# A change to a kernel

A Trainium2 kernel in Tile for eight cores. Each change is traced through the code before it is run; then its result is given, and at the end why.

## The reference

~~~python
import numpy as np
import jax
import jax.numpy as jnp
def _softmax(x, axis=-1):
    return jax.nn.softmax(x, axis=axis)
def _gelu(x):
    return jax.nn.gelu(x, approximate=True)
def _silu(x):
    return jax.nn.silu(x)
def _sigmoid(x):
    return jax.nn.sigmoid(x)
def _layernorm(x, axis=-1, eps=1e-05):
    m = jnp.mean(x, axis=axis, keepdims=True)
    v = jnp.var(x, axis=axis, keepdims=True)
    return (x - m) / jnp.sqrt(v + eps)
def _scatter_add(tgt, idx, src, axis=0):
    return tgt.at[idx].add(src)
def _segment_sum(src, seg, n):
    return jax.ops.segment_sum(src, seg, n)
kernel_name = 'mk_prb_d1_jaxref_r4_178fbd'
def setup_float32(seed: int=0):
    np.random.seed(seed)
    _w = jnp.asarray
    def _L0_attn_setup():
        import jax, jax.numpy as jnp
        import numpy as np
        B, T, DM = (4, 512, 256)
        H, DK, DV = (16, 64, 64)
        key = jax.random.key(0)
        ks = jax.random.split(key, 6)
        s = 0.02
        x = jax.random.normal(ks[0], (B, T, DM), dtype=jnp.float32)
        Wq = jax.random.normal(ks[1], (H, DM, DK), dtype=jnp.float32) * s
        Wk = jax.random.normal(ks[2], (H, DM, DK), dtype=jnp.float32) * s
        Wv = jax.random.normal(ks[3], (H, DM, DV), dtype=jnp.float32) * s
        Wo = jax.random.normal(ks[4], (H * DV, DM), dtype=jnp.float32) * s
        bo = jnp.zeros((DM,), dtype=jnp.float32)
        return {'x': x, 'Wq': Wq, 'Wk': Wk, 'Wv': Wv, 'Wo': Wo, 'bo': bo}
    _L0_attn_in = _L0_attn_setup()
    def _L0_ffn_setup():
        import jax, jax.numpy as jnp
        import numpy as np
        B, S, D = (2, 512, 256)
        I = 128
        E = 16
        TOP_K = 2
        def _mlp(x, wg, wu, wd):
            return jnp.einsum('bsi,id->bsd', jax.nn.silu(x @ wg) * (x @ wu), wd)
        key = jax.random.key(0)
        ks = jax.random.split(key, 10)
        sc_d = 1.0 / np.sqrt(D)
        sc_i = 1.0 / np.sqrt(I)
        return {'x': jax.random.normal(ks[0], (B, S, D), dtype=jnp.float32), 'gate_w': jax.random.normal(ks[1], (D, E), dtype=jnp.float32) * sc_d, 'gate_b': jnp.zeros((E,), dtype=jnp.float32), 'shared_wg': jax.random.normal(ks[2], (D, I), dtype=jnp.float32) * sc_d, 'shared_wu': jax.random.normal(ks[3], (D, I), dtype=jnp.float32) * sc_d, 'shared_wd': jax.random.normal(ks[4], (I, D), dtype=jnp.float32) * sc_i, 'experts_wg': jax.random.normal(ks[5], (E, D, I), dtype=jnp.float32) * sc_d, 'experts_wu': jax.random.normal(ks[6], (E, D, I), dtype=jnp.float32) * sc_d, 'experts_wd': jax.random.normal(ks[7], (E, I, D), dtype=jnp.float32) * sc_i}
    _L0_ffn_in = _L0_ffn_setup()
    _d = {'L0_attn_x': _L0_attn_in['x'], 'L0_attn_Wq': _L0_attn_in['Wq'], 'L0_attn_Wk': _L0_attn_in['Wk'], 'L0_attn_Wv': _L0_attn_in['Wv'], 'L0_attn_Wo': _L0_attn_in['Wo'], 'L0_attn_bo': _L0_attn_in['bo'], 'L0_ffn_gate_w': _L0_ffn_in['gate_w'], 'L0_ffn_gate_b': _L0_ffn_in['gate_b'], 'L0_ffn_shared_wg': _L0_ffn_in['shared_wg'], 'L0_ffn_shared_wu': _L0_ffn_in['shared_wu'], 'L0_ffn_shared_wd': _L0_ffn_in['shared_wd'], 'L0_ffn_experts_wg': _L0_ffn_in['experts_wg'], 'L0_ffn_experts_wu': _L0_ffn_in['experts_wu'], 'L0_ffn_experts_wd': _L0_ffn_in['experts_wd']}
    _x0 = _d['L0_attn_x']
    _d['L0_attn_x'] = jax.random.normal(jax.random.fold_in(jax.random.key(0), 1), (16, 512, 256), dtype=_x0.dtype)
    del _x0
    return _d
def reference_float32(L0_attn_x, L0_attn_Wq, L0_attn_Wk, L0_attn_Wv, L0_attn_Wo, L0_attn_bo, L0_ffn_gate_w, L0_ffn_gate_b, L0_ffn_shared_wg, L0_ffn_shared_wu, L0_ffn_shared_wd, L0_ffn_experts_wg, L0_ffn_experts_wu, L0_ffn_experts_wd):
    def _L0_attn_ref(x, Wq, Wk, Wv, Wo, bo):
        import jax, jax.numpy as jnp
        import numpy as np
        B, T, DM = (4, 512, 256)
        H, DK, DV = (16, 64, 64)
        Bx, Tx, _ = x.shape
        q = jnp.einsum('btd,hdk->bhtk', x, Wq)
        k = jnp.einsum('btd,hdk->bhtk', x, Wk)
        v = jnp.einsum('btd,hdv->bhtv', x, Wv)
        scale = k.shape[-1] ** (-0.5)
        wei = jnp.einsum('bhqk,bhsk->bhqs', q, k) * scale
        causal = jnp.tril(jnp.ones((Tx, Tx), dtype=bool))
        wei = jnp.where(causal, wei, -jnp.inf)
        wei = jax.nn.softmax(wei, axis=-1)
        out = jnp.einsum('bhqs,bhsv->bhqv', wei, v)
        out = out.transpose(0, 2, 1, 3).reshape(Bx, Tx, -1)
        out = out @ Wo + bo
        return out
    def _L0_ffn_ref(x, gate_w, gate_b, shared_wg, shared_wu, shared_wd, experts_wg, experts_wu, experts_wd):
        import jax, jax.numpy as jnp
        import numpy as np
        B, S, D = (2, 512, 256)
        I = 128
        E = 16
        TOP_K = 2
        def _mlp(x, wg, wu, wd):
            return jnp.einsum('bsi,id->bsd', jax.nn.silu(x @ wg) * (x @ wu), wd)
        router_logits = jax.nn.sigmoid(x @ gate_w + gate_b)
        expert_values, expert_indices = jax.lax.top_k(router_logits, k=TOP_K)
        expert_values = expert_values / jnp.sum(expert_values, axis=-1, keepdims=True)
        hg = jnp.einsum('bsd,edi->bsei', x, experts_wg)
        hu = jnp.einsum('bsd,edi->bsei', x, experts_wu)
        all_outputs = jnp.einsum('bsei,eid->bsed', jax.nn.silu(hg) * hu, experts_wd)
        selected = jnp.take_along_axis(all_outputs, expert_indices[..., None], axis=2)
        expert_weighted = jnp.sum(expert_values[..., None] * selected, axis=2)
        return x + _mlp(x, shared_wg, shared_wu, shared_wd) + expert_weighted
    x = L0_attn_x
    xn = _layernorm(x, axis=-1)
    x = x + _L0_attn_ref(xn, L0_attn_Wq, L0_attn_Wk, L0_attn_Wv, L0_attn_Wo, L0_attn_bo) + _L0_ffn_ref(xn, L0_ffn_gate_w, L0_ffn_gate_b, L0_ffn_shared_wg, L0_ffn_shared_wu, L0_ffn_shared_wd, L0_ffn_experts_wg, L0_ffn_experts_wu, L0_ffn_experts_wd)
    return x
_drawn_inputs = setup_float32
def setup_float32(seed=0):
    import zlib
    import numpy as np
    out = dict(_drawn_inputs(seed))
    spreads = {'L0_attn_bo': (0.0, 0.379), 'L0_ffn_gate_b': (0.0, 0.1)}
    factors = {'L0_attn_Wq': 8.0, 'L0_attn_Wk': 8.0, 'L0_attn_Wv': 5.061, 'L0_attn_Wo': 5.084}
    for name, (base, spread) in spreads.items():
        noise = np.random.default_rng([zlib.crc32(name.encode()), seed]).standard_normal(out[name].shape)
        drawn = base * np.exp(spread * noise) if base else spread * noise
        out[name] = jnp.asarray(drawn.astype(out[name].dtype))
    for name, factor in factors.items():
        out[name] = (out[name] * factor).astype(out[name].dtype)
    return out
def setup_inputs():
    return {k: jnp.asarray(v).astype(jnp.bfloat16) for k, v in setup_float32(0).items()}
def reference(**inputs):
    out = reference_float32(**{k: v.astype(jnp.float32) for k, v in inputs.items()})
    return jax.tree.map(lambda v: v.astype(jnp.bfloat16), out)
~~~

## The kernel

This version passes the check below.

~~~python
import contextlib
from concourse import bass, mybir
from concourse.libnrt import (
    PhysicalAddress,
    get_dma_mask_from_physical,
    logical_to_physical_core_id,
)
BF = mybir.dt.bfloat16
F32 = mybir.dt.float32
U32 = mybir.dt.uint32
I32 = mybir.dt.int32
ACTF = mybir.ActivationFunctionType
ALU = mybir.AluOpType
AX = mybir.AxisListType
ET = mybir.EngineType
_SH = ("core_a", "core_b", "hbm")
def input_shard_spec():
    return {"L0_attn_x": (_SH, None, None)}
def _mask_from(src_logical, dst_logical, node):
    s = logical_to_physical_core_id(src_logical, node, trn_type="TRN2")
    d = logical_to_physical_core_id(dst_logical, node, trn_type="TRN2")
    return get_dma_mask_from_physical(s, d), d
def kernel(tc, ins, outs):
    nc = tc.nc
    x_d = ins["L0_attn_x"]
    out_d = outs[0]
    pid = nc.sync.partition_id()
    NT = 8
    D = 256
    H = 16
    DK = 64
    E = 16
    I = 128
    NLOAD = 1
    RLO, RHI = 0.5, 1e25
    NM = 32
    PIECES = ((0, 2), (2, 2), (4, 1), (5, 1), (6, 1), (7, 1))
    with contextlib.ExitStack() as ctx:
        ent = ctx.enter_context
        const = ent(tc.sbuf_pool(name="const", bufs=1))
        big = ent(tc.sbuf_pool(name="big", bufs=1))
        wk = ent(tc.sbuf_pool(name="wk", bufs=2))
        ptp = ent(tc.sbuf_pool(name="ptp", bufs=4))
        ps_g = ent(tc.psum_pool(name="ps_g", bufs=8))
        scr_x = tc.dram_tile([NM * 128, D], BF, name="scr_x")
        scr_y = tc.dram_tile([NM * 128, D], BF, name="scr_y")
        x_sb = big.tile([128, NT, D], BF, name="x_sb")
        for b, j0, n in ((0, 0, 2), (0, 2, 2), (1, 0, 4)):
            nc.sync.dma_start(
                out=x_sb[:, 4 * b + j0 : 4 * b + j0 + n, :],
                in_=x_d[b, j0 * 128 : (j0 + n) * 128, :].rearrange("(j p) d -> p j d", p=128),
            )
        wq = big.tile([128, 2, H, DK], BF, name="wq")
        wkk = big.tile([128, 2, H, DK], BF, name="wkk")
        wv = big.tile([128, H, 2, DK], BF, name="wv")
        def wload(wt, nm, h0, h1):
            src = ins["L0_attn_" + nm][h0:h1, :, :].rearrange("h (p c) k -> p h c k", p=128)
            if nm == "Wv":
                nc.sync.dma_start(out=wt[:, h0:h1], in_=src)
            else:
                for c in range(2):
                    nc.sync.dma_start(out=wt[:, c, h0:h1], in_=src[:, :, c])
        wload(wkk, "Wk", 0, 8)
        wload(wq, "Wq", 0, 8)
        gw = const.tile([128, 2, E], BF, name="gw")
        nc.sync.dma_start(out=gw[:], in_=ins["L0_ffn_gate_w"][:, :].rearrange("(p c) e -> p c e", p=128))
        gb = const.tile([128, E], BF, name="gb")
        nc.sync.dma_start(out=gb[:], in_=ins["L0_ffn_gate_b"][None, :].to_broadcast([128, E]))
        wload(wv, "Wv", 0, 8)
        wload(wv, "Wv", 8, 16)
        wload(wkk, "Wk", 8, 16)
        wload(wq, "Wq", 8, 16)
        bo = const.tile([128, D], BF, name="bo")
        nc.sync.dma_start(out=bo[:], in_=ins["L0_attn_bo"][None, :].to_broadcast([128, D]))
        zt = const.tile([128, 2048], BF, name="zt")
        nc.vector.memset(zt[:], 0.0)
        for g in range(4):
            nc.sync.dma_start(out=scr_x[g * 1024 : (g + 1) * 1024, :].rearrange("(p j) d -> p (j d)", p=128), in_=zt[:])
        wg = big.tile([128, E + 1, 2, I], BF, name="wg")
        wu = big.tile([128, E + 1, 2, I], BF, name="wu")
        wd = big.tile([128, E + 1, D], BF, name="wd")
        for h in range(2):
            es = slice(8 * h, 8 * h + 8)
            nc.sync.dma_start(out=wg[:, es], in_=ins["L0_ffn_experts_wg"][es, :, :].rearrange("e (p c) i -> p e c i", p=128))
            nc.sync.dma_start(out=wu[:, es], in_=ins["L0_ffn_experts_wu"][es, :, :].rearrange("e (p c) i -> p e c i", p=128))
        nc.sync.dma_start(out=wg[:, E], in_=ins["L0_ffn_shared_wg"][:, :].rearrange("(p c) i -> p c i", p=128))
        nc.sync.dma_start(out=wu[:, E], in_=ins["L0_ffn_shared_wu"][:, :].rearrange("(p c) i -> p c i", p=128))
        nc.sync.dma_start(out=wd[:, E], in_=ins["L0_ffn_shared_wd"][:, :])
        nc.sync.dma_start(out=wd[:, 0:E], in_=ins["L0_ffn_experts_wd"][:, :, :].rearrange("e i d -> i e d"))
        wo = big.tile([128, 8, D], BF, name="wo")
        nc.sync.dma_start(out=wo[:], in_=ins["L0_attn_Wo"][:, :].rearrange("(c p) d -> p c d", p=128))
        warm = const.tile([128, 1], F32, name="warm")
        nc.vector.memset(warm[:], 1.0)
        epst = const.tile([128, 1], F32, name="epst")
        nc.vector.memset(epst[:], 1e-5)
        nc.scalar.activation(warm[:], warm[:], ACTF.Sqrt)
        ident = const.tile([128, 128], BF, name="ident")
        nc.gpsimd.memset(ident[:], 0.0)
        nc.gpsimd.affine_select(out=ident[:], in_=ident[:], compare_op=ALU.not_equal, fill=1.0, base=0, pattern=[[-1, 128]], channel_multiplier=1)
        iota16 = const.tile([128, E], F32, name="iota16")
        nc.gpsimd.iota(iota16[:], pattern=[[1, E]], base=0, channel_multiplier=0, allow_small_or_imprecise_dtypes=True)
        kthr = const.tile([128, 8], F32, name="kthr")
        nc.gpsimd.iota(kthr[:], pattern=[[128, 8]], base=0, channel_multiplier=0, allow_small_or_imprecise_dtypes=True)
        iotam = const.tile([128, 1], F32, name="iotam")
        nc.gpsimd.iota(iotam[:], pattern=[[0, 1]], base=0, channel_multiplier=1, allow_small_or_imprecise_dtypes=True)
        ones = const.tile([128, 128], BF, name="ones")
        nc.gpsimd.memset(ones[:], 1.0)
        onef = const.tile([128, E], F32, name="onef")
        nc.gpsimd.memset(onef[:], 1.0)
        tri = const.tile([128, 2, 128], BF, name="tri")
        nc.gpsimd.memset(tri[:], 1.0)
        nc.gpsimd.affine_select(out=tri[:], in_=tri[:], compare_op=ALU.is_ge, fill=0.0, base=0, pattern=[[0, 2], [1, 128]], channel_multiplier=-1)
        ltri = const.tile([128, 128], BF, name="ltri")
        nc.gpsimd.affine_select(out=ltri[:], in_=ones[:], compare_op=ALU.is_gt, fill=0.0, base=0, pattern=[[1, 128]], channel_multiplier=-1)
        vx = big.tile([128, NT, H, DK + 1], BF, name="vx")
        nc.gpsimd.memset(vx[:, :, :, DK : DK + 1], 1.0)
        for _ in range(52):
            wp = ps_g.tile([128, 128], F32, name="wp", tag="g")
            nc.tensor.matmul(wp[:], ident[:], ident[:])
        st = const.tile([128, NT, 6], F32, name="st")
        mv = const.tile([128, NT, 2], F32, name="mv")
        rstd = const.tile([128, NT], F32, name="rstd")
        xn = big.tile([128, NT, D], BF, name="xn")
        xnT = big.tile([128, 2, NT * 128], BF, name="xnT")
        def ln(b, after=None):
            for t in range(4 * b, 4 * b + 4):
                nc.vector.bn_stats(st[:, t, :], x_sb[:, t, :])
                nc.vector.bn_aggr(mv[:, t, :], st[:, t, :])
            sl = slice(4 * b, 4 * b + 4)
            nc.scalar.activation(rstd[:, sl], mv[:, sl, 1], ACTF.Sqrt, bias=epst[:])
            nc.vector.reciprocal(rstd[:, sl], rstd[:, sl])
            with tc.issue_after(after) if after else contextlib.nullcontext():
                for t in range(4 * b, 4 * b + 4):
                    nc.vector.tensor_scalar(xn[:, t, :], x_sb[:, t, :], mv[:, t, 0:1], rstd[:, t : t + 1], ALU.subtract, ALU.mult)
        def xnt(b):
            made = []
            for c in range(2):
                tp = ps_g.tile([128, 512], BF, name="tp", tag="g")
                for j in range(4):
                    nc.tensor.transpose(tp[:, j * 128 : (j + 1) * 128], xn[:, 4 * b + j, c::2], ident[:])
                if b or c:
                    made.append(nc.scalar.copy(xnT[:, c, b * 512 : (b + 1) * 512], tp[:]))
                else:
                    made.append(nc.vector.tensor_copy(xnT[:, c, b * 512 : (b + 1) * 512], tp[:]))
            return made
        res = big.tile([128, NT, D], F32, name="res")
        def resid(t):
            nc.gpsimd.tensor_tensor(res[:, t, :], x_sb[:, t, :], xn[:, t, :], ALU.add)
            nc.gpsimd.tensor_tensor(res[:, t, :], res[:, t, :], bo[:], ALU.add)
        sg = const.tile([128, NT, E], F32, name="sg")
        mx = const.tile([128, NT, 8], F32, name="mx")
        ix = const.tile([128, NT, 8], U32, name="ix")
        ixf = const.tile([128, 2, NT], F32, name="ixf")
        sm = const.tile([128, NT], F32, name="sm")
        wtop = const.tile([128, NT, 2], F32, name="wtop")
        oh = const.tile([128, 2, NT, E], F32, name="oh")
        mm = const.tile([128, NT, E], BF, name="mm")
        ce = const.tile([128, E, 8], F32, name="ce")
        cnt = const.tile([128, E], F32, name="cnt")
        endc = const.tile([128, E], F32, name="endc")
        posb = const.tile([128, NT, E], F32, name="posb")
        slf = const.tile([128, 2, NT], F32, name="slf")
        slot = const.tile([128, 2, NT], U32, name="slot")
        te = const.tile([NM, E], F32, name="te")
        tef = const.tile([NM, 1], F32, name="tef")
        teb = const.tile([NM, 1], BF, name="teb")
        tei = const.tile([1, NM], I32, name="tei")
        def router():
            lg = ps_g.tile([128, NT, E], F32, name="lg", tag="g")
            for t in range(NT):
                for c in range(2):
                    nc.tensor.matmul(lg[:, t, :], xnT[:, c, t * 128 : (t + 1) * 128], gw[:, c, :], start=(c == 0), stop=(c == 1))
            nc.vector.tensor_tensor(sg[:], lg[:], gb[:].unsqueeze(1).to_broadcast([128, NT, E]), ALU.add)
            nc.scalar.activation(sg[:], sg[:], ACTF.Exp, scale=-1.0)
            nc.vector.tensor_scalar(sg[:], sg[:], -1.0, -1.0, ALU.mult, ALU.add)
            for t in range(NT):
                nc.vector.max(mx[:, t, :], sg[:, t, :])
                nc.vector.max_index(ix[:, t, :], mx[:, t, :], sg[:, t, :])
            nc.vector.tensor_copy(ixf[:].rearrange("p k t -> p t k"), ix[:, :, 0:2])
            nc.vector.reciprocal(wtop[:], mx[:, :, 0:2])
            nc.vector.tensor_tensor(sm[:], wtop[:, :, 0], wtop[:, :, 1], ALU.add)
            nc.vector.reciprocal(sm[:], sm[:])
            nc.vector.tensor_tensor(wtop[:], wtop[:], sm[:].unsqueeze(2).to_broadcast([128, NT, 2]), ALU.mult)
            nc.vector.tensor_tensor(
                oh[:].rearrange("p k t e -> p (k t) e"),
                iota16[:].unsqueeze(1).to_broadcast([128, 2 * NT, E]),
                ixf[:].rearrange("p k t -> p (k t)").unsqueeze(2).to_broadcast([128, 2 * NT, E]),
                ALU.is_equal,
            )
            nc.vector.tensor_tensor(mm[:], oh[:, 0], oh[:, 1], ALU.add)
        def slots():
            rk = ps_g.tile([128, NT + 1, E], F32, name="rk", tag="g")
            for t in range(NT):
                for u in range(t):
                    nc.tensor.matmul(rk[:, t, :], ones[:], mm[:, u, :], start=(u == 0), stop=False)
                nc.tensor.matmul(rk[:, t, :], ltri[:], mm[:, t, :], start=(t == 0), stop=True)
            for u in range(NT):
                nc.tensor.matmul(rk[:, NT, :], ones[:], mm[:, u, :], start=(u == 0), stop=(u == NT - 1))
            nc.vector.tensor_tensor(ce[:], rk[:, NT, :].unsqueeze(2).to_broadcast([128, E, 8]), kthr[:].unsqueeze(1).to_broadcast([128, E, 8]), ALU.is_gt)
            nc.vector.tensor_reduce(cnt[:], ce[:], axis=AX.X, op=ALU.add)
            nc.vector.tensor_tensor_scan(endc[:], onef[:], cnt[:], 0.0, ALU.mult, ALU.add)
            nc.vector.tensor_tensor(cnt[:], endc[:], cnt[:], ALU.subtract)
            nc.vector.scalar_tensor_tensor(posb[:], cnt[:].unsqueeze(1).to_broadcast([128, NT, E]), 128.0, rk[:, 0:NT, :], ALU.mult, ALU.add)
            nc.vector.tensor_tensor(oh[:], oh[:], posb[:].unsqueeze(1).to_broadcast([128, 2, NT, E]), ALU.mult)
            nc.vector.tensor_reduce(slf[:], oh[:], axis=AX.X, op=ALU.add)
            nc.vector.tensor_copy(slot[:], slf[:])
            nc.vector.tensor_scalar(te[:], endc[0:NM, :], iotam[0:NM, 0:1], None, ALU.is_le)
            nc.vector.tensor_reduce(tef[:], te[:], axis=AX.X, op=ALU.add)
            nc.vector.tensor_copy(teb[:], tef[:])
        def tile_experts():
            tp = ps_g.tile([1, NM], F32, name="tep", tag="g")
            nc.tensor.matmul(tp[:], teb[:], ident[0:NM, 0:NM])
            nc.vector.tensor_scalar(tei[:], tp[:], float(E - 1), float(2 * I), ALU.min, ALU.mult)
        prev = []
        def scatter(t):
            for k in range(2):
                i = nc.gpsimd.indirect_dma_start(
                    out=scr_x[:, :],
                    out_offset=bass.IndirectOffsetOnAxis(ap=slot[:, k, t : t + 1], axis=0),
                    in_=xn[:, t, :],
                    in_offset=None,
                )
                for q in prev:
                    tc.declare_no_dep(i.ins, q.ins, reason="rows of two scatters are distinct slots")
                prev.append(i)
        ctxT = big.tile([128, 8, NT * 128], BF, name="ctxT")
        gath = [big.tile([128, 8, n, D], BF, name=f"gath{k}") for k, (t0, n) in enumerate(PIECES)]
        def mine(t):
            for k, (t0, n) in enumerate(PIECES):
                if t0 <= t < t0 + n:
                    return gath[k][:, 0, t - t0, :]
        def vproj(b, j, hf):
            t = 4 * b + j
            vp = ps_g.tile([128, 512], F32, name="vp", tag="g")
            for c in range(2):
                nc.tensor.matmul(vp[:], xnT[:, c, t * 128 : (t + 1) * 128], wv[:, hf * 8 : hf * 8 + 8, c, :], start=(c == 0), stop=(c == 1))
            nc.scalar.copy(vx[:, t, hf * 8 : hf * 8 + 8, 0:DK], vp[:].rearrange("p (h k) -> p h k", k=DK))
        def qkproj(b, qd, k, kT, qT):
            bs = slice(b * 512, (b + 1) * 512)
            p = 2 * qd + k
            for dst, w in ((kT, wkk), (qT, wq)):
                pp = ps_g.tile([128, 512], F32, name="pp", tag="g")
                for c in range(2):
                    nc.tensor.matmul(pp[:], w[:, c, 2 * p : 2 * p + 2, :], xnT[:, c, bs], start=(c == 0), stop=(c == 1))
                if (dst is kT and (qd < 2 if b == 0 else True)) or (b == 0 and qd == 0 and k):
                    nc.scalar.copy(dst[:, k, :], pp[:])
                else:
                    nc.vector.tensor_copy(dst[:, k, :], pp[:])
        def scores(kT, qT, k, i, out_ap_of, q0):
            for hh in range(2):
                pr = slice(64 * hh, 64 * hh + 64)
                nc.tensor.matmul(out_ap_of(hh), kT[pr, k, i * 128 : (i + 1) * 128], qT[pr, k, q0:512])
        def mask(pt, o, on_dve):
            blk = pt[:, :, o : o + 128]
            if on_dve:
                nc.vector.tensor_tensor(blk, blk, tri[:], ALU.mult)
            else:
                nc.gpsimd.affine_select(out=blk, in_=blk, compare_op=ALU.is_ge, fill=0.0, base=0, pattern=[[0, 2], [1, 128]], channel_multiplier=-1)
        def sc_ab(kT, qT, k, pts, on_dve):
            sA = [ps_g.tile([128, 512], F32, name=f"sA{hh}", tag="g") for hh in range(2)]
            scores(kT, qT, k, 0, lambda hh: sA[hh][:], 0)
            sB = [ps_g.tile([128, 512], F32, name=f"sB{hh}", tag="g") for hh in range(2)]
            scores(kT, qT, k, 1, lambda hh: sB[hh][:, 0:384], 128)
            scores(kT, qT, k, 3, lambda hh: sB[hh][:, 384:512], 384)
            pA = ptp.tile([128, 2, 512], BF, name="pA")
            for hh in range(2):
                nc.scalar.activation(pA[:, hh, :], sA[hh][:], ACTF.Exp, scale=0.125)
            mask(pA, 0, on_dve)
            pB = ptp.tile([128, 2, 512], BF, name="pB")
            for hh in range(2):
                nc.scalar.activation(pB[:, hh, :], sB[hh][:], ACTF.Exp, scale=0.125)
            for o in (0, 384):
                mask(pB, o, on_dve)
            pts[k, 0] = (pA, 0)
            pts[k, 1] = (pB, -128)
            pts[k, 3] = (pB, 0)
        def sc_c(kT, qT, pts, on_dve):
            sC = [ps_g.tile([128, 512], F32, name=f"sC{hh}", tag="g") for hh in range(2)]
            for k in range(2):
                scores(kT, qT, k, 2, lambda hh: sC[hh][:, k * 256 : k * 256 + 256], 256)
            pC = ptp.tile([128, 2, 512], BF, name="pC")
            for hh in range(2):
                nc.scalar.activation(pC[:, hh, :], sC[hh][:], ACTF.Exp, scale=0.125)
            for o in (0, 256):
                mask(pC, o, on_dve)
            pts[0, 2] = (pC, -256)
            pts[1, 2] = (pC, 0)
        rcall = const.tile([128, 8, 4, 4], F32, name="rcall")
        def pv(b, qd, pts, j, cs):
            rc = rcall[:, 4 * b + qd, j, :]
            cp = ps_g.tile([128, 4, DK + 1], F32, name="cp", tag="g")
            for k in range(2):
                for hh in range(2):
                    for i in range(j + 1):
                        pt, off = pts[k, i]
                        nc.tensor.matmul(
                            cp[:, 2 * k + hh, :],
                            pt[:, hh, off + j * 128 : off + (j + 1) * 128],
                            vx[:, 4 * b + i, 2 * (2 * qd + k) + hh, :],
                            start=(i == 0),
                            stop=(i == j),
                        )
            nc.vector.reciprocal(rc, cp[:, :, DK])
            return nc.vector.tensor_tensor(cs[:, j], cp[:, :, 0:DK], rc.unsqueeze(2).to_broadcast([128, 4, DK]), ALU.mult)
        def ctrans_j(b, qd, cs, j):
            t = 4 * b + j
            ct = ps_g.tile([128, 2, 128], BF, name="ctj", tag="g")
            for k in range(2):
                nc.tensor.transpose(ct[:, k, :], cs[:, j, 2 * k : 2 * k + 2, :], ident[:])
            nc.vector.tensor_copy(ctxT[:, 2 * qd : 2 * qd + 2, t * 128 : (t + 1) * 128], ct[:])
        def ctrans(b, qd, cs):
            ct = ps_g.tile([128, 2, 4, 128], BF, name="ct", tag="g")
            for k in range(2):
                for j in range(4):
                    nc.tensor.transpose(ct[:, k, j, :], cs[:, j, 2 * k : 2 * k + 2, :], ident[:])
            nc.vector.tensor_copy(ctxT[:, 2 * qd : 2 * qd + 2, b * 512 : (b + 1) * 512], ct[:].rearrange("p k j q -> p k (j q)"))
        hTs = big.tile([128, NT * 128], BF, name="hTs")
        def glu(gp, up, dst, n):
            th = wk.tile([128, n], F32, name=f"th{n}")
            nc.scalar.activation(th[:], gp, ACTF.Tanh, scale=0.5)
            hg = wk.tile([128, n], F32, name=f"hg{n}")
            nc.vector.scalar_tensor_tensor(hg[:], th[:], 1.0, gp, ALU.add, ALU.mult)
            nc.vector.scalar_tensor_tensor(dst, hg[:], 0.5, up, ALU.mult, ALU.mult)
        def shared(b):
            bs = slice(b * 512, (b + 1) * 512)
            for h in range(2):
                hs = slice(b * 512 + h * 256, b * 512 + h * 256 + 256)
                gu = ps_g.tile([128, 2, 256], F32, name="gu", tag="g")
                for w, k in ((wg, 0), (wu, 1)):
                    for c in range(2):
                        nc.tensor.matmul(gu[:, k, :], w[:, E, c, :], xnT[:, c, hs], start=(c == 0), stop=(c == 1))
                glu(gu[:, 0, :], gu[:, 1, :], hTs[:, hs], 256)
        evs = []
        def load_experts():
            for h in range(NLOAD):
                n = NM // NLOAD
                _, vals = nc.values_load_multi_w_load_instructions(
                    tei[0:1, h * n : (h + 1) * n], engines=[ET.PE], min_val=0, max_val=(E - 1) * 2 * I,
                    skip_runtime_bounds_check_because="a count clamped to 15, times 256, when written",
                )
                evs.extend(vals)
        def moe_steps(g):
            st = {}
            def load():
                xe = wk.tile([128, 4, D], BF, name="xe", bufs=3)
                nc.sync.dma_start(out=xe[:], in_=scr_x[g * 512 : (g + 1) * 512, :].rearrange("(j p) d -> p j d", p=128))
                tp = ps_g.tile([128, 2, 512], BF, name="xt", tag="g")
                for c in range(2):
                    for j in range(4):
                        nc.tensor.transpose(tp[:, c, j * 128 : (j + 1) * 128], xe[:, j, c::2], ident[:])
                xeT = wk.tile([128, 2, 512], BF, name="xeT")
                nc.vector.tensor_copy(xeT[:], tp[:])
                st["xeT"] = xeT
            def gate(m):
                xeT = st["xeT"]
                gu = ps_g.tile([128, 2, 2 * I], F32, name="gu", tag="g")
                for w, k in ((wg, 0), (wu, 1)):
                    wf = w[:, :, :, :].rearrange("p e c i -> p (e c i)")
                    for u in range(2):
                        j = 2 * m + u
                        for c in range(2):
                            nc.tensor.matmul(gu[:, k, u * I : (u + 1) * I], wf[:, bass.ds(evs[4 * g + j] + c * I, I)], xeT[:, c, j * I : (j + 1) * I], start=(c == 0), stop=(c == 1))
                hT = wk.tile([128, 2 * I], BF, name="hT", bufs=6)
                glu(gu[:, 0, :], gu[:, 1, :], hT[:], 2 * I)
                st["hT", m] = hT
            def down(m):
                if m == 0:
                    ysb = wk.tile([128, 4, D], BF, name="ysb")
                    st["ysb"] = ysb
                ysb = st["ysb"]
                wdf = wd[:, :, :].rearrange("p e d -> p (e d)")
                yp = ps_g.tile([128, 2, D], F32, name="yp", tag="g")
                for u in range(2):
                    nc.tensor.matmul(yp[:, u, :], st["hT", m][:, u * I : (u + 1) * I], wdf[:, bass.ds(evs[4 * g + 2 * m + u], D)])
                nc.scalar.copy(ysb[:, 2 * m : 2 * m + 2, :], yp[:])
                if m == 1:
                    nc.sync.dma_start(out=scr_y[g * 512 : (g + 1) * 512, :].rearrange("(j p) d -> p j d", p=128), in_=ysb[:])
            return {"L": load, "G0": lambda: gate(0), "G1": lambda: gate(1), "D0": lambda: down(0), "D1": lambda: down(1)}
        ygs = {}
        def combine(t):
            yg = wk.tile([128, 2, D], BF, name="yg", bufs=8)
            ygs[t] = yg
            for k in range(2):
                nc.gpsimd.indirect_dma_start(
                    out=yg[:, k, :],
                    out_offset=None,
                    in_=scr_y[:, :],
                    in_offset=bass.IndirectOffsetOnAxis(ap=slot[:, k, t : t + 1], axis=0),
                )
        def weigh(t, after):
            with tc.issue_after(after):
                for k in range(2):
                    nc.vector.scalar_tensor_tensor(res[:, t, :], ygs[t][:, k, :], wtop[:, t, k : k + 1], res[:, t, :], ALU.mult, ALU.add)
        def outp(t):
            ts = slice(t * 128, (t + 1) * 128)
            op = ps_g.tile([128, D], F32, name="op", tag="g")
            nc.tensor.matmul(op[:], hTs[:, ts], wd[:, E, :], start=True, stop=False)
            for p in range(8):
                nc.tensor.matmul(op[:], ctxT[:, p, ts], wo[:, p, :], start=False, stop=(p == 7))
            nc.vector.tensor_tensor(mine(t), op[:], res[:, t, :], ALU.add)
        ops = {}
        def outp_a(t):
            ts = slice(t * 128, (t + 1) * 128)
            op = ps_g.tile([128, D], F32, name="opp", tag="g")
            ops[t] = op[:]
            nc.tensor.matmul(ops[t], hTs[:, ts], wd[:, E, :], start=True, stop=False)
            for p in range(6):
                nc.tensor.matmul(ops[t], ctxT[:, p, ts], wo[:, p, :], start=False, stop=False)
        def outp_b(t):
            ts = slice(t * 128, (t + 1) * 128)
            for p in (6, 7):
                nc.tensor.matmul(ops[t], ctxT[:, p, ts], wo[:, p, :], start=False, stop=(p == 7))
            nc.vector.tensor_tensor(mine(t), ops[t], res[:, t, :], ALU.add)
        okf = const.tile([128, 128], F32, name="okf")
        okc = const.tile([128, 2], F32, name="okc")
        okb = const.tile([128, 2], BF, name="okb")
        flg = const.tile([128, 2], F32, name="flg")
        fa = const.tile([128, 8, 2], F32, name="fa")
        bad = const.tile([1, 1], I32, name="bad")
        badf = const.tile([1, 1], F32, name="badf")
        SPLIT = (0, 7, 8)
        def check_range(i):
            r = rcall[:, SPLIT[i] : SPLIT[i + 1]].rearrange("p a j h -> p (a j h)")
            o = okf[:, 16 * SPLIT[i] : 16 * SPLIT[i + 1]]
            nc.vector.tensor_scalar(o, r, RLO, None, ALU.is_gt)
            nc.vector.scalar_tensor_tensor(o, r, RHI, o, ALU.is_lt, ALU.mult)
            nc.vector.tensor_reduce(okc[:, i : i + 1], o, axis=AX.X, op=ALU.add)
            nc.vector.tensor_copy(okb[:, i : i + 1], okc[:, i : i + 1])
        def share_flag(cc):
            fp = ps_g.tile([128, 2], F32, name="fp", tag="g")
            nc.tensor.matmul(fp[:], ones[:], okb[:])
            for i in range(2):
                nc.vector.tensor_scalar(flg[:, i : i + 1], fp[:, i : i + 1], 128.0 * 16.0 * (SPLIT[i + 1] - SPLIT[i]) - 0.5, None, ALU.is_lt)
            cc.remote_dma_broadcast_einops(fa[:], flg[:], remote_sem=cc.sems[len(PIECES)], repeat="R p f -> S p R f")
            cc.wait_inc(cc.sems[len(PIECES)], 16, acquire=[fa[:]])
        def exact(b):
            bs = slice(b * 512, (b + 1) * 512)
            with tc.For_i(0, 8, 1) as p:
                kT = wk.tile([128, 2, 512], BF, name="kT")
                qT = wk.tile([128, 2, 512], BF, name="qT")
                for dst, w in ((kT, wkk), (qT, wq)):
                    pp = ps_g.tile([128, 512], F32, name="pp", tag="g")
                    for c in range(2):
                        wf = w[:, c].rearrange("p h k -> p (h k)")
                        nc.tensor.matmul(pp[:], wf[:, bass.ds(p * 128, 128)], xnT[:, c, bs], start=(c == 0), stop=(c == 1))
                    nc.vector.tensor_copy(dst[:, 0, :], pp[:])
                for j in range(4):
                    n = (j + 1) * 128
                    cx = wk.tile([128, 2, DK], BF, name="cx", bufs=1)
                    for hh in range(2):
                        pr = slice(64 * hh, 64 * hh + 64)
                        sp = ps_g.tile([128, 512], F32, name="sp", tag="g")
                        nc.tensor.matmul(sp[:, 0:n], qT[pr, 0, j * 128 : n], kT[pr, 0, 0:n])
                        sf = wk.tile([128, 512], F32, name="sf", bufs=1)
                        nc.vector.tensor_copy(sf[:, 0:n], sp[:, 0:n])
                        dg = sf[:, j * 128 : n]
                        nc.gpsimd.affine_select(out=dg, in_=dg, compare_op=ALU.is_ge, fill=-3.0e38, base=0, pattern=[[-1, 128]], channel_multiplier=1)
                        sm1 = wk.tile([128, 3], F32, name="sm1", bufs=1)
                        nc.vector.tensor_reduce(sm1[:, 0:1], sf[:, 0:n], axis=AX.X, op=ALU.max)
                        nc.vector.tensor_scalar(sm1[:, 0:1], sm1[:, 0:1], -0.125, None, ALU.mult)
                        pb = ptp.tile([128, 2, 512], BF, name="pA")
                        nc.scalar.activation(pb[:, 0, 0:n], sf[:, 0:n], ACTF.Exp, scale=0.125, bias=sm1[:, 0:1], accum_out=sm1[:, 1:2])
                        nc.vector.reciprocal(sm1[:, 2:3], sm1[:, 1:2])
                        tp = ps_g.tile([128, 512], BF, name="ptt", tag="g")
                        for i in range(j + 1):
                            nc.tensor.transpose(tp[:, i * 128 : (i + 1) * 128], pb[:, 0, i * 128 : (i + 1) * 128], ident[:])
                        nc.vector.tensor_copy(pb[:, 1, 0:n], tp[:, 0:n])
                        cp = ps_g.tile([128, DK], F32, name="cpx", tag="g")
                        for i in range(j + 1):
                            nc.tensor.matmul(cp[:], pb[:, 1, i * 128 : (i + 1) * 128], vx[:, 4 * b + i, bass.ds(2 * p + hh, 1), 0:DK], start=(i == 0), stop=(i == j))
                        nc.vector.tensor_scalar(cx[:, hh, :], cp[:], sm1[:, 2:3], None, ALU.mult)
                    ct = ps_g.tile([128, 128], BF, name="ctx", tag="g")
                    nc.tensor.transpose(ct[:], cx[:].rearrange("p h k -> p (h k)"), ident[:])
                    nc.vector.tensor_copy(ctxT[:, bass.ds(p, 1), b * 512 + j * 128 : b * 512 + n].rearrange("p a q -> p (a q)"), ct[:])
            for t in range(4 * b, 4 * b + 4):
                outp(t)
        def redo():
            nc.vector.tensor_reduce(badf[:], fa[0:1].rearrange("p r f -> p (r f)"), axis=AX.X, op=ALU.max)
            nc.vector.tensor_copy(bad[:], badf[:])
            flag = nc.values_load(bad[:], min_val=0, max_val=1, skip_runtime_bounds_check_because="a maximum of comparison results")
            with tc.If(flag == 1):
                exact(0)
                exact(1)
                with tc.collective(replica_groups=[list(range(8))], shared_outs=[g[:] for g in gath], sems=len(PIECES)) as cc:
                    for k in range(len(PIECES)):
                        send(cc, k)
                        gstore(k)
        def send(cc, k):
            for arm in tc.SwitchCoreId([ET.Pool], n=256):
                rank = arm.logical % 8
                base = arm.logical - rank
                if rank:
                    mask, dphys = _mask_from(arm.logical, base, arm.node_id_4)
                    pa = PhysicalAddress.from_phys(dphys, node_id=arm.node_id_4)
                    cc.remote_dma(
                        gath[k][:, rank],
                        gath[k][:, 0],
                        remote_sem=cc.sems[k],
                        pid=pa.pnc,
                        routing_id=pa.rid,
                        dma_engine_mask=mask,
                    )
                else:
                    if k == 0:
                        cc.wait_entry_barrier(synchronizes=[g[:] for g in gath])
                    tot = 0
                    for r in range(1, 8):
                        tot += bin(_mask_from(base + r, base, arm.node_id_4)[0]).count("1")
                    cc.wait_inc(cc.sems[k], tot, acquire=[gath[k][:, 1:8]])
        def gstore(k):
            t0, n = PIECES[k]
            for t in range(t0, t0 + n):
                b, j = t // 4, t % 4
                dst = out_d[b::2, j * 128 : (j + 1) * 128, :].rearrange("r p d -> p r d")
                nc.sync.dma_start(out=dst, in_=gath[k][:, :, t - t0, :], cond=pid == 0, cond_hint=False)
        with tc.collective(replica_groups=[list(range(8))], shared_outs=[g[:] for g in gath] + [fa[:]], sems=len(PIECES) + 1) as cc, tc.manual_schedule(engines={ET.PE}):
            units = [(b, qd) for b in range(2) for qd in range(4)]
            kq = {}
            live = {}
            def ship(k):
                send(cc, k)
                gstore(k)
            def proj(n, k):
                b, qd = units[n]
                if n not in kq:
                    kT = wk.tile([128, 2, 512], BF, name="kT")
                    qT = wk.tile([128, 2, 512], BF, name="qT")
                    kq[n] = (kT, qT)
                qkproj(b, qd, k, *kq[n])
            def S(n, i):
                live.setdefault(n, {})
                if i < 2:
                    sc_ab(*kq[n], i, live[n], n not in (3, 4, 7))
                else:
                    sc_c(*kq[n], live[n], n not in (3, 4, 7))
            css = {}
            def P(n, j):
                b, qd = units[n]
                if j == 0:
                    cs = wk.tile([128, 4, 4, DK], BF, name="cs")
                    css[n] = cs
                norm = pv(b, qd, live[n], j, css[n])
                if n in (5, 6):
                    weigh(4 * (n - 5) + j, norm.ins)
            def C(n):
                ctrans(*units[n], css[n])
            mo = [moe_steps(g) for g in range(8)]
            flat = []
            for r in range(11):
                for ph, lag in (("D0", 3), ("L", 0), ("G0", 1), ("D1", 3), ("G1", 1)):
                    g = r - lag
                    if 0 <= g < 8:
                        flat.append(mo[g][ph])
            V = lambda b, j, hf: (lambda: vproj(b, j, hf))
            v0 = [V(0, j, hf) for j in range(4) for hf in range(2)]
            v1 = [V(1, j, hf) for j in range(4) for hf in range(2)]
            SC = lambda t: (lambda: scatter(t))
            CB = lambda t: (lambda: combine(t))
            OA = lambda t: (lambda: outp(t))
            NOP = lambda: None
            RS = lambda t: (lambda: resid(t))
            SH = lambda b: (lambda: shared(b))
            fill = {
                0: v0[0:4] + [slots] + v0[4:8] + [tile_experts, SC(0), SC(1), SC(2)],
                1: v1[0:2] + [SC(3), SC(4)] + v1[2:4] + [SC(5), SH(0)],
                2: v1[4:6] + [SC(6)] + v1[6:8] + [SC(7), SH(1)],
                3: [load_experts] + flat[0:18],
                4: flat[18:40] + [RS(t) for t in range(8)],
                5: [CB(0), CB(1), CB(2), CB(3)],
                6: [CB(4), CB(5), CB(6), CB(7), NOP, NOP, NOP, OA(0), OA(1), lambda: ship(0), OA(2), OA(3), lambda: ship(1)],
                7: [],
            }
            ln(0)
            first = xnt(0)
            proj(0, 0)
            ln(1, after=first[0].ins)
            with tc.issue_after(first[1].ins):
                nc.scalar.activation(warm[:], rstd[:, 4:5], ACTF.Exp)
            xnt(1)
            router()
            proj(0, 1)
            for n in range(8):
                mains = [lambda n=n: S(n, 0)]
                if n:
                    mains += [lambda n=n, j=j: P(n - 1, j) for j in (0, 1)]
                if n + 1 < 8:
                    mains.append(lambda n=n: proj(n + 1, 0))
                mains.append(lambda n=n: S(n, 1))
                if n:
                    mains += [lambda n=n, j=j: P(n - 1, j) for j in (2, 3)]
                if n + 1 < 8:
                    mains.append(lambda n=n: proj(n + 1, 1))
                mains.append(lambda n=n: S(n, 2))
                if n:
                    mains.append(lambda n=n: C(n - 1))
                fl = fill[n]
                done = 0
                for i, m in enumerate(mains):
                    m()
                    upto = len(fl) * (i + 1) // len(mains)
                    for f in fl[done:upto]:
                        f()
                    done = upto
            CJ = lambda j: ctrans_j(1, 3, css[7], j)
            check_range(0)
            P(7, 0)
            P(7, 1)
            outp_a(4)
            P(7, 2)
            outp_a(5)
            P(7, 3)
            check_range(1)
            CJ(0)
            CJ(1)
            outp_b(4)
            ship(2)
            outp_a(6)
            CJ(2)
            outp_b(5)
            ship(3)
            outp_a(7)
            CJ(3)
            outp_b(6)
            ship(4)
            outp_b(7)
            ship(5)
            share_flag(cc)
        redo()
~~~

## The check

Each version is built for the chip and then run in the instruction-level simulator with its race detector on. The run must end, and the outputs must be finite and agree with the reference within bounds. A version can fail by a data race, a semaphore race, a deadlock, NaN or inf, wrong values, a read of memory that it has not written, or a refusal by the build. The simulator fills memory that was never written with NaN and refuses most reads of bytes that still belong to an earlier tile. Tile gives a tile its slot at its first write; tiles of one tag take their slots in the order in which the code first writes them, while other ready work may be reordered; a deadlock over slots is found when the kernel is built.

## Change 1, to the kernel above

~~~diff
--- before.py
+++ after.py
@@ -264,11 +264,11 @@
             scores(kT, qT, k, 3, lambda hh: sB[hh][:, 384:512], 384)
             pA = ptp.tile([128, 2, 512], BF, name="pA")
             for hh in range(2):
-                nc.scalar.activation(pA[:, hh, :], sA[hh][:], ACTF.Exp, scale=0.125)
+                nc.scalar.activation(pA[:, hh, :], sA[hh][:], ACTF.Exp, scale=12.5)
             mask(pA, 0, on_dve)
             pB = ptp.tile([128, 2, 512], BF, name="pB")
             for hh in range(2):
-                nc.scalar.activation(pB[:, hh, :], sB[hh][:], ACTF.Exp, scale=0.125)
+                nc.scalar.activation(pB[:, hh, :], sB[hh][:], ACTF.Exp, scale=12.5)
             for o in (0, 384):
                 mask(pB, o, on_dve)
             pts[k, 0] = (pA, 0)
@@ -280,7 +280,7 @@
                 scores(kT, qT, k, 2, lambda hh: sC[hh][:, k * 256 : k * 256 + 256], 256)
             pC = ptp.tile([128, 2, 512], BF, name="pC")
             for hh in range(2):
-                nc.scalar.activation(pC[:, hh, :], sC[hh][:], ACTF.Exp, scale=0.125)
+                nc.scalar.activation(pC[:, hh, :], sC[hh][:], ACTF.Exp, scale=12.5)
             for o in (0, 256):
                 mask(pC, o, on_dve)
             pts[0, 2] = (pC, -256)
~~~

### Trace

**Step 1. The diff, hunk by hunk.**
- Hunk 1, `sc_ab`: the multiplier of the two Exp activations from `sA`/`sB` to `pA`/`pB` goes from 0.125 to 12.5. It touches PSUM tag "g" and ptp tags "pA" and "pB". Shapes and indices are unchanged.
- Hunk 2, `sc_c`: the same multiplier, from `sC` to `pC`.
- No semaphore, slot, loop or send changes. `exact` keeps `scale=0.125`.

**Step 2. Operand legality and order.** `scale=12.5` is an immediate, as 0.125 was. By the Trainium skill (ScalarE: Activation LUTs), an ACTIVATE computes func(scale*in + bias) with an immediate or pointer scale. The table set is still Exp's. Reads and writes are byte for byte those of before, so every dependency and slot turn is the same. No new race or deadlock source appears here.

**Step 3. Size of the exponent.** `xn` is layer-normed, so its entries have variance about 1 over 256 columns. Wq and Wk are normal times 0.02 times 8, or 0.16. A q or k entry has standard deviation 0.16*16 = 2.56. A score sums 64 products, giving 2.56*2.56*8, about 52. Times 0.125 that is about 6.5, and exp of a 6-sigma value is near e^39, finite. Times 12.5 it is about 650. fp32 exp overflows above about 88, which is 0.14 sigma. Roughly 45% of the scores overflow, in the first unit (n=0, k=0) already.

**Step 4. First trip by hand.** `S(0, 0)` fills `sA[0]` and `sA[1]` and activates into `pA[:, 0, :]` and `pA[:, 1, :]`. Nearly half of those results are +inf; the skill states that exp of +Inf gives +Inf, and bf16 has the same exponent range as fp32, so inf is stored. For n=0 `on_dve` is true: `nc.vector.tensor_tensor(blk, blk, tri[:], ALU.mult)` forms inf*0 = NaN at masked places. For n in 3, 4, 7 `affine_select` fills zeros there, but inf stays elsewhere.

**Step 5. Spread.** `pv` multiplies inf by `vx` of mixed signs, so `cp` holds inf and NaN. The ones column gives an inf or NaN denominator, and `reciprocal` gives 0 or NaN. The normalised `cs` has inf*0 = NaN. `ctrans` puts the NaN in `ctxT`. `outp` puts it in `gath`, and `gstore` writes it to `out_d`. Middle units behave alike, and so does the last, n=7.

**Step 6. Does the guard catch it?** `check_range` asks r > 0.5 and r < 1e25. A zero or NaN compares false, so counts fall short. `fp` is below 128*16*7-0.5 and `flg` is 1. The compared values are finite 0 or 1, so `okc`, `fp`, `fa` and `bad` are finite. `redo` takes its If. With the old scale, row sums of exp with deviation 6.5 exceed 2 on many rows, so r > 0.5 failed there too. The redo was therefore already the route in the passing version.

**Step 7. Does the redo depend on anything polluted?** `exact` reads `xnT`, `wkk`, `wq`, `vx`, `hTs`, `res`, `wd` and `wo`. None comes from `pA`, `cs` or `ctxT`; `weigh` adds `ygs` rows from the expert path, only ordered after `norm.ins`. `exact` subtracts the row maximum via `bias=sm1[:, 0:1]`. It rewrites `ctxT` for p 0..7 and j 0..3 in both b, all 1024 columns. `outp(t)` for t 0..7 rewrites each `mine(t)`; its first matmul has `start=True`, so PSUM NaNs are overwritten. The second collective resends all six pieces. The final outputs would then be finite and right.

**Step 8. What remains.** Final values are repaired, but inf and NaN are certain midway: from the first Exp, in `pA`, and later in a first store to the output. The check lists NaN or inf as a failure. The Trainium skill does not say whether the simulator stops at a non-finite intermediate, and the printed lines do not show it.

**Step 9. Weighing.** No race, hang, space or shape fault was found, and wrong final values are closed by the redo. The one certain event is non-finite data on the way, on every schedule, first at the Exp of `S(0, 0)`, well before the guard. The forecast is that the run is stopped for it; a pass remains possible if only final outputs are examined, closed then by `with tc.If(flag == 1):`.

Verdict before the run: it produces NaN or inf (chance of passing: 30 in 100).

### Result

The version produced NaN or inf.

~~~text
concourse.bass_interp.WorkerFailure: Worker process crashed during simulation: 1 (exit code 1), 2 (exit code 1), 3 (exit code 1), 4 (exit code 1), 5 (exit code 1), 6 (exit code 1), 7 (exit code 1), 8 (exit code 1)
Worker 1 raised bass_rust.NonfiniteError: dt.float32@sA0_447_set:[[512, 128], [1, 512]]_acted has 29269 nonfinite elements, 44.66094970703125%
(The other workers' errors are in this exception's `raised`, and on stderr.)
~~~

## Why change 1 failed

Another version passed the same check. Against the failing version (the hunks that bear on the fault; 9 others are left out):

~~~diff
--- before.py
+++ after.py
@@ -32,7 +32,9 @@
     E = 16
     I = 128
     NLOAD = 1
-    RLO, RHI = 0.5, 1e25
+    RLO, RHI = 1e-30, 1e33
+    SHIFT = 24.0
+    WLIM = (32.0 * 85.0) ** 2
     NM = 32
     PIECES = ((0, 2), (2, 2), (4, 1), (5, 1), (6, 1), (7, 1))
     with contextlib.ExitStack() as ctx:
@@ -264,11 +294,11 @@
             scores(kT, qT, k, 3, lambda hh: sB[hh][:, 384:512], 384)
             pA = ptp.tile([128, 2, 512], BF, name="pA")
             for hh in range(2):
-                nc.scalar.activation(pA[:, hh, :], sA[hh][:], ACTF.Exp, scale=12.5)
+                nc.scalar.activation(pA[:, hh, :], sA[hh][:], ACTF.Exp, scale=0.125, bias=-SHIFT)
             mask(pA, 0, on_dve)
             pB = ptp.tile([128, 2, 512], BF, name="pB")
             for hh in range(2):
-                nc.scalar.activation(pB[:, hh, :], sB[hh][:], ACTF.Exp, scale=12.5)
+                nc.scalar.activation(pB[:, hh, :], sB[hh][:], ACTF.Exp, scale=0.125, bias=-SHIFT)
             for o in (0, 384):
                 mask(pB, o, on_dve)
             pts[k, 0] = (pA, 0)
@@ -280,7 +310,7 @@
                 scores(kT, qT, k, 2, lambda hh: sC[hh][:, k * 256 : k * 256 + 256], 256)
             pC = ptp.tile([128, 2, 512], BF, name="pC")
             for hh in range(2):
-                nc.scalar.activation(pC[:, hh, :], sC[hh][:], ACTF.Exp, scale=12.5)
+                nc.scalar.activation(pC[:, hh, :], sC[hh][:], ACTF.Exp, scale=0.125, bias=-SHIFT)
             for o in (0, 256):
                 mask(pC, o, on_dve)
             pts[0, 2] = (pC, -256)
~~~

The message names the Exp output of `sA0`, the float32 value "acted" before it is stored as bf16: 29269 of 128*512 = 65536 elements are nonfinite, 44.66%. The cause is `nc.scalar.activation(pA[:, hh, :], sA[hh][:], ACTF.Exp, scale=12.5)`.

A q or k entry has deviation 0.16*16 = 2.56, and a raw score 2.56*2.56*8, about 52. Times 12.5 that is about 655, and fp32 exp overflows above about 88.7, or 0.135 sigma. A normal variable exceeds that about 44.6% of the time, which matches.

The rule, from the message, is that the simulator stops at a nonfinite result of an activation. In the passing kernel `scale=0.125` protected the same lines: deviation about 6.5, so six sigma is about e^39.

The repair restores 0.125 and adds `bias=-SHIFT`, with SHIFT 24.0. Restoring 0.125 is what cures the overflow, as the kernel before change 1 passed with it and no shift. The factor e^-24 cancels in the normalisation and adds margin below the limit. The wider `RLO, RHI` fit the shifted sums.

By the code, the overflow makes `check_range` raise the flag, and `redo` recomputes all tiles in `exact` with 0.125 and the row maximum, then stores again (not run). By the printed code the outputs would thus be recovered, but the simulator stops before that point.

On a chip. Only the checker objects to this; by the code and the pages no harm to the result on a chip follows (not run).

The trace in hindsight. The forecast was right. Step 3 decided it: its "Roughly 45%" matches 44.66%, and step 4 named the right buffer, `sA[0]`.

Step 5 is false in "gives an inf or NaN denominator, and `reciprocal` gives 0 or NaN": some rows have finite or zero sums. For query 0 in a unit masked by `affine_select`, one strongly negative score gives a zero sum, whose reciprocal is inf (not run). The conclusion is unaffected.

The open doubt of step 8, whether a nonfinite intermediate stops the run, is settled for the result of an activation: it does, before any mask, `pv` or `redo`. Steps 6 and 7, on the redo route, follow from the code but no run shows them.

To carry over. When a change scales the input of an Exp, estimate the spread of the scores from the inputs and compare it with fp32's limit near 88. A later recomputation does not help under a checker that stops at the first nonfinite result of an activation.
